# A change to a kernel

A Trainium2 kernel in raw Bass. Each change is traced through the code before it is run; then its result is given, and at the end why.

## The inputs

From the reference program:

~~~python
kernel_name = 'mk_gnn_ffn_d1_gnn_r8_6a3e82'
~~~

The reference program's inputs, by name, type and shape:

~~~text
x: float32 [6250, 256]
src: int32 [200000]
dst: int32 [200000]
edge_attr_16: float32 [200000, 16]
edge_attr_4: float32 [200000, 4]
L0_gnn_W_n: float32 [256, 256]
L0_gnn_attn_l: float32 [8, 32, 4]
L0_gnn_attn_r: float32 [8, 32, 4]
L0_gnn_attn_m: float32 [8, 16, 4]
L0_ffn_router_w: float32 [8, 256]
L0_ffn_w1: float32 [8, 682, 256]
L0_ffn_w2: float32 [8, 256, 682]
L0_ffn_w3: float32 [8, 682, 256]
~~~

## The kernel

This version passes the check below. Parts that the changes do not touch are left out, as marked.

~~~python
import concourse.bass as bass
from concourse import mybir
# ... lines 3 to 9 stand in the diff
ds = bass.ds
P = 128
NODES, DIM = 6250, 256
EDGES = 200000
HEADS, HDIM, T, F = 8, 32, 4, 16
HT = HEADS * T
EXPERTS, HID = 8, 682
# ... lines 17 to 25 left out
G = 2
ITEM = G * P
QI = 4
QT = QI * G
NI = 16
BT = NI * G
QUADS = NI // QI
BATCHES = -(-((EDGES + BLOCKS * (ITEM - 1)) // ITEM + 1) // NI)
ITEMS = BATCHES * NI
# ... lines 35 to 42 left out
HALF = HID // 2
W13 = 2 * HID
TILES = (2 * NODES + EXPERTS * (P - 1)) // P
CAP = ROWS + P
SPARE = EXPERTS * (CAP + P)
SLOTS = SPARE + 2 * P
RW = DIM + 4
# ... lines 50 to 62 stand in the diff
EARLY = 5
assert BLOCKS % BC == 0 and TILES % BC == 0
class Steps:
    def __init__(self, eng, sem):
        self.eng, self.sem, self.base = eng, sem, 0
    def __call__(self, ins):
        ins.then_inc(self.sem, 1)
# ... lines 70 to 83 left out
    dve.scalar_tensor_tensor(mv[:, :, 1], tmp[:, :, 1], 1.0 / DIM, tmp[:, :, 0], ALU.mult, ALU.add).then_inc(var_ok, 1)
    dve.wait_ge(var_ok, count)
def node_view(dram):
    return dram.rearrange("(b p) d -> p b d", p=P)
def gnn_moe_kernel(nc, x, src, dst, edge16, edge4, w_n, attn_l, attn_r, attn_m, router_w, w1, w2, w3, out):
    def dram(name, shape, dt=F32):
        return nc.dram_tensor(name, shape, dt, kind="Internal").ap()
# ... lines 91 to 97 stand in the diff
    slots_x = dram("slots_x", (SLOTS, RW))
    with ExitStack() as ctx:
        in_steps = []
        def sem(name, lasting=False):
            handle = nc.alloc_semaphore(name=name)
            if not lasting:
                in_steps.append(handle)
# ... lines 105 to 109 left out
        def sb(stack, name, shape, dt=F32):
            return stack.enter_context(nc.sbuf_tensor(name, shape, dt))
        def ps(stack, name, shape):
            return stack.enter_context(nc.psum_tensor(name, shape, F32))
        dve_step, act_step, pool_step = (sem(n, lasting=True) for n in ("dve_step", "act_step", "pool_step"))
        dve_steps = Steps(nc.vector, dve_step)
        tick = sem("tick", lasting=True)
        ident = sb(ctx, "ident", [P, P])
        ones = sb(ctx, "ones", [P, P])
# ... lines 119 to 125 stand in the diff
        def take(n, count):
            at = [work[:, taken[0] + c * n:taken[0] + (c + 1) * n] for c in range(count)]
            taken[0] += n * count
            assert taken[0] <= (BLOCKS + 1) * PW
            return at
        edges_ctx = ctx.enter_context(ExitStack())
        er = sb(edges_ctx, "er", [P, BLOCKS + 1, HT])
# ... lines 133 to 136 left out
        start_ctx = ctx.enter_context(ExitStack())
# ... lines 138 to 144 left out
        with ExitStack() as st:
# ... lines 146 to 166 left out
            ident_zero, consts, x_in, w_in, dst_in, dst_none = map(
                sem, ("ident_zero", "consts", "x_in", "w_in", "dst_in", "dst_none"))
# ... lines 169 to 172 left out
            with nc.Block() as block:
                @block.gpsimd
                def _(pool):
# ... lines 176 to 184 left out
                    pool.memset(cnt[:, 0:1], 0.0).then_inc(dst_none, 1)
                    pool.memset(ident[:, :], 0.0).then_inc(ident_zero, 1)
                    pool.memset(ones[:, :], 1.0).then_inc(consts, 1)
                    pool.iota(iota_row[:, :], pattern=[[1, P]], base=0, channel_multiplier=0,
                              allow_small_or_imprecise_dtypes=True).then_inc(consts, 1)
                    pool.iota(part[:, :], pattern=[[0, 1]], base=0, channel_multiplier=1,
                              allow_small_or_imprecise_dtypes=True).then_inc(consts, 1)
# ... lines 192 to 198 stand in the diff
                    sp.dma_start(dst_sb[0:1, 1:COLS + 1], dst[0:COLS].unsqueeze(0)).then_inc(dst_in, 16)
                    for lo, hi in ((1, 113), (113, EP)):
                        sp.dma_start(dst_sb[lo:hi, :], bass.AP(dst.tensor, lo * COLS - 1, [(COLS, hi - lo), (1, COLS + 1)])).then_inc(dst_in, 16)
                    xv = x[0:(BLOCKS - 1) * P, :].rearrange("(b p) d -> p b d", p=P)
                    sp.dma_start(xall[:, 0:BLOCKS - 1, :], xv).then_inc(x_in, 16)
                    sp.dma_start(wall[:, :, 0:DIM], w_n.rearrange("(k p) d -> p k d", p=P)).then_inc(w_in, 16)
                    sp.dma_start(rt_rows[:, :], router_w).then_inc(w_in, 16)
# ... lines 206 to 245 left out
                def _(act):
# ... lines 247 to 302 left out
                def _(dve):
# ... lines 304 to 349 left out
                            rows_out(b + u, u)
                    for b in range(BLOCKS - 3, BLOCKS):
                        if b + 2 < BLOCKS:
                            dve.wait_ge(xt_ps, b + 1)
                            norm(b + 2, b % 2)
                        dve.wait_ge(f_out[b % 2], (b - b % 2) * 8)
# ... lines 356 to 362 stand in the diff
                            last = pe.transpose(ps_w[:, k * DIM + m * P:k * DIM + (m + 1) * P],
                                                wall[:, m, k * P:(k + 1) * P], ident[:, :])
                    last.then_inc(wt_ps, 1)
                    for k in range(KC):
                        pe.transpose(ps_f[0][:, k * EXPERTS:(k + 1) * EXPERTS], rt_rows[:, k * P:(k + 1) * P],
                                     ident[0:EXPERTS, 0:EXPERTS])
# ... lines 369 to 375 left out
                    def turn(b, u):
                        pe.wait_ge(xn_ok, b + 1)
                        for k in range(KC):
                            last = pe.transpose(ps_t[u][:, k * P:(k + 1) * P],
                                                xn[:, u, k * P:(k + 1) * P], ident[:, :])
# ... lines 381 to 404 left out
        with ExitStack() as st:
# ... lines 406 to 432 left out
            with nc.Block() as block:
                @block.sync
                def _(sp):
# ... lines 436 to 447 left out
                def _(pool):
# ... lines 449 to 464 left out
                def _(dve):
# ... lines 466 to 469 left out
                    dve_steps(dve.tensor_scalar(steps_k[:, :], w_iota[:, :], float(ITEM), None, ALU.mult))
                    dve_steps(dve.tensor_scalar(passed[:, :], steps_k[0:BLOCKS, :], nblk[:, :], 0.0, ALU.is_lt, ALU.add,
                                                accum_out=nit[:, :]))
                    dve.scalar_tensor_tensor(dq[:, :], nit[:, :], -float(ITEM), nblk[:, :], ALU.mult, ALU.add).then_inc(nit_ok, 1)
# ... lines 474 to 482 left out
                    for g in range(2):
                        at = slice(g * HI, (g + 1) * HI)
                        dve_steps(dve.scalar_tensor_tensor(start_f[:, at], w_iota[0:1, at], float(ITEM), ps_b[0:1, g * 512:g * 512 + HI],
# ... lines 486 to 488 left out
                def _(pe):
# ... lines 490 to 503 left out
                    with pe.Fori(0, EXPERTS // 2) as i:
                        for u in range(2):
                            pe.wait_ge(wrow_in[u], i * 16 + 16)
                            for n, outs in enumerate(weight_turns(u)):
                                pe.wait_ge(turned_sb, i * (2 * TURNS) + (u * TURNS + n + 1))
                                tile = ps_wt[(u * TURNS + n) % 2]
                                for o, w, rows in outs:
                                    k = rows.shape[0]
                                    last = pe.transpose(tile[0:w, o:o + k], rows, ident[0:k, 0:k])
                                last.then_inc(turned, 1)
                @block.scalar
                def _(act):
# ... lines 516 to 525 left out
                                                    tile[:, :].rearrange("p (c d) -> p c d", c=2)[:, :, 0:DIM])
                                else:
                                    act.copy(w2o[u][:, c, :], tile[:, 0:DIM])
                                    last = act.copy(w2o[u][0:HLAST, c + 1, :], tile[0:HLAST, 512:512 + DIM])
                                last.then_inc(turned_sb, 1)
        start_ctx.close()
        with ExitStack() as st:
# ... lines 533 to 542 stand in the diff
            e16 = [sb(st, f"e16_{w}", [P, BT, F]) for w in range(2)]
            mask = [sb(st, f"mask{w}", [P, BT, T]) for w in range(2)]
            e16_t = [sb(st, f"e16_t{u}", [P, P]) for u in range(2)]
            hot_t = [sb(st, f"hot_t{u}", [P, QT, P]) for u in range(2)]
            hot = [sb(st, f"hot{u}", [P, QT, P]) for u in range(2)]
            neg_rel = [sb(st, f"neg_rel{w}", [P, BT]) for w in range(2)]
            neg_part = sb(st, "neg_part", [P, 1])
            term = sb(st, "term", [P, QT, HT])
            summed = sb(st, "summed", [P, BT, HEADS])
            score = sb(st, "score", [P, G, NI, HEADS])
            weight = sb(st, "weight", [P, BT, HEADS])
            top_t = sb(st, "top_t", [P, ITEM])
# ... lines 555 to 564 left out
            picked = sb(st, "picked", [P, 2, NI])
            carry = sb(st, "carry", [P, 2])
            less = sb(st, "less", [P, HEADS])
            scale = sb(st, "scale", [P, HEADS])
            ps_p = ps(st, "ps_p", [P, 512])
            ps_term = [ps(st, f"ps_term{u}", [P, 512]) for u in range(2)]
            ps_acc = [ps(st, f"ps_acc{u}", [P, 512]) for u in range(SUM_BANKS)]
# ... lines 572 to 578 stand in the diff
            drop_at = ps_l[:, 96:96 + HEADS]
            prep_at = ps_l[:, P:2 * P]
            def of_item(ap, u):
                return ap[:, u * G:(u + 1) * G, :]
            def in_tile(ap, j):
                return ap.rearrange("q (p j) -> q j p", j=G)[:, j, :]
            def tile_of(u, j):
                return u * G + j
            def in_ring(k):
                return k % ROW_ITEMS * G
            def one_ahead(i, w):
                return (i, 0) if w else (i - 1, 1)
            (prep_ok, stored, prep_ps, rows_ok, idx_ok, taken_ok, rel_ok, first_ok, far_ok, item_made, e16_ps, e16_sb, term_ps, term_used, scored, xs_ps,
             ends_ok, ends_ps, linked, carry_ps, tops_ok, back_ps, less_max, p_ok, exp_ok, less_ok, scale_ok, rescaled, msg_ok, square_ok, hot_ok,
             acc_done, added, e3_const) = map(sem, (
                 "prep_ok", "stored", "prep_ps", "rows_ok", "idx_ok", "taken_ok", "rel_ok", "first_ok", "far_ok", "item_made", "e16_ps", "e16_sb", "term_ps",
# ... lines 595 to 598 left out
            gathered = [sem(f"gathered{q}") for q in range(2 * QUADS)]
# ... lines 600 to 607 left out
            def is_batch(i, w, off=0):
                return not isinstance(i, int) or 0 <= i * 2 + w + off < BATCHES
            def quad(w, v, off):
                at = w * QUADS + v + off
                return at, at % (2 * QUADS), at // (2 * QUADS)
            def is_quad(i, at):
                return not isinstance(i, int) or 0 <= i * (2 * QUADS) + at < BATCHES * QUADS
            def item(w, v, u, off):
                at = w * NI + v * QI + u + off
                return at, at % (2 * NI)
# ... lines 618 to 623 left out
            with nc.Block() as block:
                @block.sync
                def _(sp):
                    def load_records(batch, w):
                        for u in range(NI):
                            k0 = sp.value_load(start_i[0:1, ds(batch * NI + u, 1)], min_val=0, max_val=EDGES)
                            sp.dma_start(of_item(rec[w], u).rearrange("p j c -> p (j c)"),
                                         rec_d[ds(k0, ITEM), :].rearrange("(p j) c -> p (j c)", j=G)).then_inc(rec_in[w], 16)
# ... lines 632 to 635 left out
                    def penalties(i, w):
                        after_apart(sp, pen_ok, batches(i, w, 1, 1))
                        sp.dma_start(pen_in_rows[:, :], pen_d[1 - w].unsqueeze(1).to_broadcast([NI, HEADS, ITEM])).then_inc(pen_in[1 - w], 16)
                    def targets(i, w):
                        after_apart(sp, item_made, batches(i, w, QUADS, QUADS))
# ... lines 641 to 643 left out
                        sp.dma_start(rel_d[w].rearrange("(t p) -> t p", p=P), rel_b[:, :]).then_inc(stored, 16)
                        sp.dma_start(pen_d[w].rearrange("i (j p) -> (i j) p", p=P), pen_s[BT:2 * BT, :]).then_inc(stored, 16)
                        wait_apart(sp, stored, batches(i, w, 32, 96), tick)
                        sp.dma_start(dst_row[w][:, :, :].rearrange("p t n -> p (t n)"), rel_d[w].partition_broadcast(P)).then_inc(dst_row_in[w], 16)
                    def slot(i, w):
                        if is_batch(i, w, 3):
                            records(i, w)
                        if is_batch(i, w, 1):
                            penalties(i, w)
                        if is_batch(i, w, 2):
# ... lines 654 to 656 left out
                    sp.wait_ge(rec_in[0], 16 * NI * (BATCHES // 2))
                @block.gpsimd
                def _(pool):
                    def slot(i, w):
                        if not is_batch(i, w):
                            return
                        wait_apart(pool, idx_ok, batches(i, w, 1, 1), tick)
                        for u in range(NI):
                            k = batches(i, w, NI, u)
                            after_apart(pool, acc_done, k - ROW_ITEMS + 1)
                            for j in range(G):
                                t = tile_of(u, j)
                                pool.indirect_dma_start(rows[:, in_ring(k) + j, :], None, table,
                                                        bass.IndirectOffsetOnAxis(ap=idx[w][:, t:t + 1], axis=0)).then_inc(
                                                            gathered[w * QUADS + u // QI], 16)
                    all_slots(slot)
                @block.tensor
                def _(pe):
                    def turn_e16(i, at, s, r):
                        k1 = i * (2 * QUADS) + (at + 1)
                        pe.wait_ge(taken_ok, (i + r) * 2 + (s // QUADS + 1))
                        after(pe, e16_sb, k1 - 1)
                        pe.transpose(e16_at, e16[s // QUADS][:, s % QUADS * QT:(s % QUADS + 1) * QT, :].rearrange("p t f -> p (t f)"),
                                     ident[:, :]).then_inc(e16_ps, 1)
                    def edge_terms(i, at, s):
                        k1 = i * (2 * QUADS) + (at + 1)
                        pe.wait_ge(e16_sb, k1)
                        after(pe, term_used, k1 - 2)
                        pe.matmul(ps_term[s % 2][:, 0:QT * HT], e16_t[s % 2][:, :], bm[:, :, :].rearrange("p t d -> p (t d)"), start=True, stop=False).then_inc(edges_ps, 1)
                        pe.wait_ge(item_made, k1)
                    def right_terms(i, at, s, u):
                        b = pe.value_load(blk_i[0:1, ds(i * (2 * NI) + (at * QI + u), 1)], min_val=0, max_val=BLOCKS)
# ... lines 689 to 692 left out
                        if u == QI - 1:
                            last.then_inc(term_ps, 1)
                    def sums(i, at, m):
                        k1 = i * (2 * NI) + (at + 1)
                        if m % NI == 0:
                            pe.wait_ge(exp_ok, i * 2 + (at // NI + 1))
                        pe.wait_ge(msg_ok, k1)
                        pe.wait_ge(hot_ok, i * (2 * QUADS) + (at // QI + 1))
                        after(pe, added, k1 - SUM_BANKS)
                        for j in range(G):
                            last = pe.matmul(ps_acc[(k1 - 1) % SUM_BANKS][:, 0:PW], hot[m // QI % 2][:, m % QI * G + j, :], rows[:, in_ring(i * (2 * NI) + at) + j, 0:PW],
                                             start=(j == 0), stop=(j == G - 1))
                        last.then_inc(acc_done, 1)
                    def turn_scores(i, w):
                        after(pe, less_max, batches(i, w, 1))
                        wait_apart(pe, scored, batches(i, w, 1, 1), tick)
                        for j in range(G):
                            last = pe.transpose(in_tile(x_at, j), score[:, j, :, :].rearrange("p i h -> p (i h)"), ident[:, :])
                        last.then_inc(xs_ps, 1)
                    def item_ends(i, w):
                        if is_batch(i, w, 2):
                            pe.wait_ge(rows_ok, batches(i, w, 1, 3))
                        wait_apart(pe, ends_ok, batches(i, w, 1, 1), tick)
                        pe.matmul(ends_at, head_sel[:, :], ends[:, :, :], start=True, stop=True).then_inc(ends_ps, 1)
# ... lines 717 to 720 left out
                        pe.matmul(drop_at, ones[:, :], drop_d[:, :], start=True, stop=True).then_inc(carry_ps, 1)
                    def back(i, w):
                        wait_apart(pe, tops_ok, batches(i, w, 1, 1), tick)
                        for j in range(G):
                            last = pe.transpose(back_at[:, j * P:(j + 1) * P], in_tile(top_t[:, :], j), ident[:, :])
                        last.then_inc(back_ps, 1)
# ... lines 727 to 733 stand in the diff
                            at3, s3, r3 = quad(w, v, E16_AHEAD)
                            for u in range(QI):
                                if is_quad(i, at1):
                                    if u == 0:
                                        edge_terms(i, at1, s1)
                                    right_terms(i, at1, s1, u)
                                at, m = item(w, v, u, -SUM_LAG)
                                if is_item(i, at):
# ... lines 742 to 756 stand in the diff
                def _(act):
                    def copy_e16(i, at, s):
                        k1 = i * (2 * QUADS) + (at + 1)
                        act.wait_ge(e16_ps, k1)
                        after(act, edges_ps, k1 - 2)
                        act.copy(e16_t[s % 2][:, :], e16_at).then_inc(e16_sb, 1)
                    def compare(i, at, s, r):
                        k1 = i * (2 * QUADS) + (at + 1)
                        act.wait_ge(dst_row_in[s // QUADS], (i + r) * 16 + 16)
                        after(act, term_ps, k1 - 2)
                        act.activation(hot_t[s % 2][:, :, :], dst_row[s // QUADS][:, s % QUADS * QT:(s % QUADS + 1) * QT, :], ACT.Square,
                                       bias=neg_part[:, 0:1]).then_inc(far_ok, 1)
                    def mark(i, at, s):
                        k1 = i * (2 * QUADS) + (at + 1)
                        act.wait_ge(far_ok, k1)
                        act.activation(hot_t[s % 2][:, :, :], hot_t[s % 2][:, :, :], ACT.Relu, bias=1.0, scale=-1.0).then_inc(item_made, 1)
                    def squares(i, at, m):
                        k1 = i * (2 * NI) + (at + 1)
                        if m % NI == 0:
                            act.wait_ge(rel_ok, i * 2 + (at // NI + 1))
                        after(act, acc_done, k1 - 2 * QI)
                        for j in range(G):
                            t = tile_of(m % NI, j)
                            act.activation(hot[m // QI % 2][:, t % QT, :], iota_row[:, :], ACT.Square, bias=neg_rel[m // NI][:, t:t + 1]).then_inc(square_ok, 1)
                    def one_hot(i, at, s):
                        k1 = i * (2 * QUADS) + (at + 1)
                        act.wait_ge(square_ok, i * (2 * QUADS * QT) + (at + 1) * QT)
                        act.activation(hot[s % 2][:, :, :], hot[s % 2][:, :, :], ACT.Relu, bias=1.0, scale=-1.0).then_inc(hot_ok, 1)
                    def exp_batch(i, w):
# ... lines 786 to 789 left out
                        n = min(BT, ROW_ITEMS * G - at)
                        for lo, hi, to in ((0, n, at), (n, BT, 0)):
# ... lines 792 to 799 left out
                    def turn_penalties(i, w):
                        act.wait_ge(pen_in[w], i * 16 + 16)
                        after(act, tops_ok, batches(i, w, 1))
                        act.copy(pen_t[:, 0:ITEM].rearrange("q (p j) -> q p j", j=G),
                                 pen_in_rows[:, :].rearrange("q (j p) -> q p j", j=G)).then_inc(pen_ok, 1)
                    def unpack(i, w):
                        act.wait_ge(rec_in[w], i * (16 * NI) + 32 * NI)
                        after(act, term_used, batches(i, w, QUADS, QUADS))
                        after(act, e16_ps, batches(i, w, QUADS, QUADS))
                        act.copy(mask[w][:, :, :], rec[w][:, :, RC - F - T:RC - F])
                        act.copy(e16[w][:, :, :], rec[w][:, :, RC - F:RC]).then_inc(taken_ok, 1)
# ... lines 811 to 837 stand in the diff
                @block.vector
                def _(dve):
                    step = dve_steps
                    dve.tensor_scalar(neg_part[:, :], part[:, :], -1.0, None, ALU.mult).then_inc(e3_const, 1)
                    for w in range(2):
                        step(dve.memset(prep_f[w][:, :], 0.0))
                    step(dve.memset(pen_t[:, ITEM:ITEM + 1], 0.0))
                    heads_of = ident[:, :].rearrange("p (i h) -> p h i", h=HEADS)
                    items_of = ident[:, :].rearrange("p (i h) -> p i h", h=HEADS)
# ... lines 847 to 849 left out
                    step(dve.tensor_copy(head_sel_t[:, :, :], ident[:, 0:HEADS].unsqueeze(1).to_broadcast([P, NI, HEADS])))
# ... lines 851 to 856 left out
                    def prepare(i, w):
                        dve.wait_ge(rec_in[w], i * (16 * NI) + 32 * NI)
                        after(dve, prep_ps, batches(i, w, 1, 1))
                        of_items = base[:, ds(batches(i, w, NI, 2 * NI), NI)]
                        dve.tensor_tensor(prep_f[w][:, 0:BT].rearrange("p (i j) -> p i j", j=G), rec[w][:, :, 1].rearrange("p (i j) -> p i j", j=G),
                                          of_items.unsqueeze(2).to_broadcast([P, NI, G]), ALU.subtract)
                        dve.tensor_copy(prep_f[w][:, BT:2 * BT], rec[w][:, :, 2]).then_inc(prep_ok, 1)
                    def take_prep(i, w):
                        dve.wait_ge(prep_ps, batches(i, w, 1, 3))
                        after(dve, stored, batches(i, w, 32, 64))
                        dve.tensor_scalar(rel_b[:, :], prep_at[0:BT, :], float(P), None, ALU.min)
                        dve.tensor_copy(pen_s[BT:2 * BT, :], prep_at[BT:2 * BT, :]).then_inc(rows_ok, 1)
                    def take_idx(i, w):
                        dve.tensor_copy(idx[w][:, :], rec[w][:, :, 0]).then_inc(idx_ok, 1)
                    def relate(i, w):
                        after(dve, hot_ok, batches(i, w, QUADS, -QUADS))
                        dve.wait_ge(prep_ok, batches(i, w, 1, 1))
                        dve.tensor_scalar(neg_rel[w][:, :], prep_f[w][:, 0:BT], -1.0, None, ALU.mult).then_inc(rel_ok, 1)
                    def first_node(i, w):
                        dve.wait_ge(dst_row_in[w], i * 16 + 16)
                        after(dve, less_ok, batches(i, w, 1))
                        dve.tensor_tensor(first[:, :], dst_row[w][:, 0, 0:1], part[:, :], ALU.is_equal).then_inc(first_ok, 1)
                    def left_and_right(i, w, v):
                        k1, s = i * (2 * QUADS) + (w * QUADS + v + 1), w * QUADS + v
                        dve.wait_ge(term_ps, k1)
                        dve.wait_ge(gathered[s], i * (16 * QT) + 16 * QT)
                        z = ps_term[s % 2][:, 0:QT * HT].rearrange("p (t d) -> p t d", t=QT)
                        at = in_ring(batches(i, w, NI, v * QI))
# ... lines 885 to 887 left out
                        dve.wait_ge(term_used, k1)
                        step(dve.tensor_reduce(summed[:, v * QT:(v + 1) * QT, :],
                                               term[:, :, :].rearrange("p t (h d) -> p t h d", h=HEADS), AX.X, ALU.add))
                    def scores(i, w):
                        for j in range(G):
                            s2 = summed[:, :, :].rearrange("p (i j) h -> p j i h", j=G)[:, j, :, :]
                            last = dve.scalar_tensor_tensor(score[:, j, :, :], s2, SLOPE, s2, ALU.mult, ALU.max)
                        last.then_inc(scored, 1)
                    def whole_items(i, w):
                        dve.wait_ge(pen_ok, batches(i, w, 1, 1))
                        step(dve.tensor_reduce(whole[:, :], pen_t[:, 0:ITEM], AX.X, ALU.min))
                        dve.tensor_scalar(ends[:, 2, :], item_sel[:, :], whole[:, :], None, ALU.mult)
                        step(dve.tensor_scalar(head_pen[:, :], item_sel[:, :], pen_t[:, 0:1], None, ALU.mult))
                    def item_tops(i, w):
                        dve.wait_ge(xs_ps, batches(i, w, 1, 1))
                        step(dve.tensor_tensor_scan(x_at, pen_t[:, 0:ITEM], x_at, -BIG, ALU.add, ALU.max))
                        step(dve.tensor_tensor_scan(top_t[:, ::-1], pen_t[:, 1:ITEM + 1][:, ::-1], x_at[:, ::-1], -BIG, ALU.add, ALU.max))
                        dve.tensor_scalar(ends[:, 0, :], item_sel[:, :], x_at[:, ITEM - 1:ITEM], None, ALU.mult)
                        dve.scalar_tensor_tensor(ends[:, 1, :], item_sel[:, :], top_t[:, 0:1], head_pen[:, :], ALU.mult, ALU.add).then_inc(ends_ok, 1)
                    def link(i, w):
                        dve.wait_ge(ends_ps, batches(i, w, 1, 1))
                        at = ends_at[0:HEADS, :, :]
                        dve.tensor_copy(whole_h[:, :], at[:, 2, :])
                        step(dve.tensor_copy(links[0:HEADS, 0:1], links[0:HEADS, NI:NI + 1]))
                        dve.tensor_tensor_scan(links[0:HEADS, 1:NI + 1], whole_h[:, :], at[:, 0, :], links[0:HEADS, 0:1], ALU.add, ALU.max)
                        step(dve.tensor_tensor_scan(links[0:HEADS, 17:17 + NI][:, ::-1], whole_h[:, ::-1], at[:, 1, :][:, ::-1], -BIG, ALU.add, ALU.max))
                        step(dve.tensor_scalar(drop[0:HEADS, :], links[0:HEADS, 0:1], links[0:HEADS, 17:18], 0.0, ALU.subtract, ALU.min))
                        dve.tensor_scalar(drop_d[:, :], ident[:, 0:HEADS], drop[:, :], None, ALU.mult).then_inc(linked, 1)
                    def tops(i, w):
                        dve.wait_ge(carry_ps, batches(i, w, 1, 1))
                        dve.wait_ge(first_ok, batches(i, w, 1, 1))
                        after(dve, scale_ok, batches(i, w, 1))
                        dve.tensor_scalar(less[:, :], drop_at, first[:, :], None, ALU.mult).then_inc(less_ok, 1)
                        step(dve.tensor_tensor(picked[:, :, :], carry_at, item_sel[:, :].unsqueeze(1).to_broadcast([P, 2, NI]), ALU.mult))
                        step(dve.tensor_reduce(carry[:, :], picked[:, :, :], AX.X, ALU.add))
                        step(dve.tensor_tensor_scan(x_at, pen_t[:, 0:ITEM], x_at, carry[:, 0:1], ALU.add, ALU.max))
                        dve.tensor_tensor_scan(top_t[:, ::-1], pen_t[:, 1:ITEM + 1][:, ::-1], x_at[:, ::-1], carry[:, 1:2],
                                               ALU.add, ALU.max).then_inc(tops_ok, 1)
                    def below_top(i, w):
                        dve.wait_ge(back_ps, batches(i, w, 1))
                        after(dve, exp_ok, batches(i, w, 1, -1))
                        dve.tensor_tensor(weight[:, :, :].rearrange("p (i j) h -> p j i h", j=G), score[:, :, :, :],
                                          back_at.rearrange("p (j i h) -> p j i h", j=G, h=HEADS), ALU.subtract).then_inc(less_max, 1)
# ... lines 931 to 936 left out
                    def add(i, at, m):
                        k1 = i * (2 * NI) + (at + 1)
                        b = dve.value_load(blk_i[0:1, ds(i * (2 * NI) + at, 1)], min_val=0, max_val=BLOCKS)
                        so_far = acc[:, ds(b, 1), :, :].rearrange("p a h d -> p (a h) d")
                        after(dve, added, k1 - 1)
                        if m % NI == 0:
                            n1 = i * 2 + (at // NI + 1)
# ... lines 944 to 951 stand in the diff
                        for v in range(QUADS):
                            for u in range(QI):
                                at, m = item(w, v, u, -ADD_LAG)
                                if is_item(i, at):
                                    add(i, at, m)
# ... lines 957 to 990 stand in the diff
        w13 = sb(ctx, "w13", [P, EXPERTS, KC * W13])
        tile_expert = sb(ctx, "tile_expert", [1, TILES], I32)
        tile_row = sb(ctx, "tile_row", [1, TILES], I32)
        tile_rank = sb(ctx, "tile_rank", [P, TILES])
        with ExitStack() as st:
            wide = [P, BC, EXPERTS]
# ... lines 997 to 1014 left out
            chosen = sb(st, "chosen", [P, EXPERTS, BC])
            within = sb(st, "within", [P, EXPERTS, BC])
            so_far = [sb(st, f"so_far{u}", [P, EXPERTS, BC]) for u in range(2)]
            carry_on = sb(st, "carry_on", [P, EXPERTS, BC])
            none = sb(st, "none", [P, EXPERTS, 1])
            slots_f = sb(st, "slots_f", [P, 2, BC])
# ... lines 1021 to 1026 stand in the diff
            tiles = sb(st, "tiles", [P, EXPERTS])
            tend = sb(st, "tend", [P, EXPERTS])
            skip = sb(st, "skip", [1, EXPERTS])
            tau = sb(st, "tau", [P, TILES])
            past = sb(st, "past", [P, TILES, EXPERTS])
            texp = sb(st, "texp", [P, TILES])
            row_f = sb(st, "row_f", [1, TILES])
# ... lines 1034 to 1040 left out
            (r_const, x_zero, x2_ok, stats_ok, var_ok, std_ok, xn_ok, xt_ps, xt_sb, l_ps, less_ok, exp_done, pick_ok, slot_ps, slot_used, row_ok,
             count_ps, pad_ok, pads_out, dummy_out) = map(sem, (
                 "r_const", "x_zero", "x2_ok", "stats2_ok", "var2_ok", "std2_ok", "xn2_ok", "xt2_ps", "xt2_sb", "l_ps", "less_top", "exp_done", "pick_ok",
# ... lines 1044 to 1054 left out
            with nc.Block() as block:
                @block.gpsimd
                def _(pool):
                    pool.iota(rank[:, :], pattern=[[-1, EXPERTS]], base=EXPERTS, channel_multiplier=0,
                              allow_small_or_imprecise_dtypes=True).then_inc(r_const, 1)
                    pool.iota(first_row[:, :], pattern=[[CAP, EXPERTS]], base=0, channel_multiplier=0,
                              allow_small_or_imprecise_dtypes=True).then_inc(r_const, 1)
                    pool.iota(token[:, :], pattern=[[P, BLOCKS]], base=0, channel_multiplier=1,
                              allow_small_or_imprecise_dtypes=True).then_inc(r_const, 1)
# ... lines 1064 to 1069 stand in the diff
                    pool.wait_ge(pool_step, 2)
                    pool.affine_select(out=not_above[:, :], in_=not_above[:, :], compare_op=ALU.is_ge, fill=-1.0, base=-1,
                                       pattern=[[1, P]], channel_multiplier=-1).then_inc(r_const, 1)
                    for b in range(BLOCKS):
                        g, j = divmod(b, BC)
                        pool.wait_ge(row_ok, g + 1)
                        for k in range(2):
# ... lines 1077 to 1081 left out
                def _(sp):
                    def load(g):
                        lo, hi = g * BC, (g + 1) * BC
                        if g == GROUPS - 1:
                            sp.wait_ge(x_zero, 1)
                            sp.dma_start(xg[g % RING][0:LAST, BC - 1, :], x[(BLOCKS - 1) * P:NODES, :]).then_inc(x_in[g % RING], 16)
                            hi -= 1
# ... lines 1089 to 1096 stand in the diff
                        sp.wait_ge(x2_ok, g + 1)
                        sp.dma_start(x2_dram[g * BC * P:(g + 1) * BC * P, :].rearrange("(b p) d -> p b d", p=P), xg[g % RING][:, :, :]).then_inc(x2_out[g % RING], 16)
                        if g + RING < GROUPS:
                            sp.wait_ge(xn_ok, (g + 1) * BC)
                            sp.wait_ge(x2_out[g % RING], 16 * (g // RING + 1))
                            load(g + RING)
                    sp.wait_ge(pad_ok, 1)
# ... lines 1104 to 1111 left out
                def _(act):
# ... lines 1113 to 1149 left out
                def _(pe):
                    def turn(b):
# ... lines 1152 to 1154 left out
                        for k in range(KC):
                            last = pe.transpose(ps_t[b % 2][:, k * P:(k + 1) * P], row[b // BC % RING][:, b % BC, k * P:(k + 1) * P], ident[:, :])
# ... lines 1157 to 1172 left out
                    def turn_weights(n):
                        pe.wait_ge(wrow_in[n % W_RING], 32 * (n // W_RING + 1))
                        for k in range(KC):
                            if n or k:
                                pe.wait_ge(w_sb, KC * n + k)
                            for c in range(HCH):
                                w = P if c < HCH - 1 else HLAST
                                last = pe.transpose(ps_w13[:, c * P:c * P + w], wrow[n % W_RING][0:w, c, k * P:(k + 1) * P], ident[0:w, 0:w])
# ... lines 1181 to 1196 left out
                def _(dve):
# ... lines 1198 to 1254 left out
                    def send(g):
# ... lines 1256 to 1270 left out
                        dve.wait_ge(slot_used, g + 1)
                        dve.tensor_tensor(pick1[:, :, :], pick1[:, :, :], slot[:, :, :], ALU.mult)
                        step(dve.tensor_tensor(pick2[:, :, :], pick2[:, :, :], slot[:, :, :], ALU.mult))
                        dve.tensor_reduce(slots_f[:, 0, :], pick1[:, :, :], AX.X, ALU.add)
                        step(dve.tensor_reduce(slots_f[:, 1, :], pick2[:, :, :], AX.X, ALU.add))
                        if last:
# ... lines 1277 to 1283 stand in the diff
                    for g in range(GROUPS):
                        choose(g)
                        if g + 1 < GROUPS:
                            normal(g + 1)
                        send(g)
                        if g == GROUPS - 1 - RING:
# ... lines 1290 to 1316 left out
        with ExitStack() as st:
# ... lines 1318 to 1343 left out
            with nc.Block() as block:
                @block.sync
                def _(sp):
# ... lines 1347 to 1361 left out
                def _(pool):
# ... lines 1363 to 1369 left out
                def _(act):
# ... lines 1371 to 1398 left out
                def _(dve):
# ... lines 1400 to 1429 left out
                def _(pe):
                    def turn(i, v):
                        pe.wait_ge(xs_in[v], i * 16 + 16)
                        for k in range(KC):
                            last = pe.transpose(ps_t[:, k * P:(k + 1) * P], xs[v][:, k * P:(k + 1) * P], ident[:, :])
# ... lines 1435 to 1442 left out
                    def turn_h(v):
                        for c in range(HCH):
                            w = min(P, HID - c * P)
                            last = pe.transpose(ps_g[0:w, ht_at(c):ht_at(c) + P], hs[v][:, c * P:c * P + w], ident[:, :])
# ... lines 1447 to 1509 left out
~~~

## The check

Each version is built for the chip and then run in the instruction-level simulator with its race detector on. The run must end, and the outputs must be finite and agree with the reference within bounds. A version can fail by a data race, a semaphore race, a deadlock, NaN or inf, wrong values, a read of memory that it has not written, or a refusal by the build. The simulator fills memory that was never written with NaN and refuses most reads of bytes that still belong to an earlier tile.

## Change 1, to the kernel above

~~~diff
--- before.py
+++ after.py
@@ -3,7 +3,7 @@
 from contextlib import ExitStack
 F32 = mybir.dt.float32
 I32 = mybir.dt.int32
-BF16 = mybir.dt.bfloat16
+U8 = mybir.dt.uint8
 ALU = mybir.AluOpType
 ACT = mybir.ActivationFunctionType
 AX = mybir.AxisListType
@@ -50,13 +50,15 @@
 RING = 3
 W_RING = 2
 ROUNDS = BATCHES // 2
-LAG = 22
-SUM_LAG = 24
-ADD_LAG = 27
+HOT_LAG = 24
+LAG = 27
+SUM_LAG = 29
+ADD_LAG = 32
 SUM_BANKS = 4
 E16_STEP = 1
+E16_BANK = (E16_STEP - SUM_LAG) % SUM_BANKS
 E16_AHEAD = 3
-ROW_ITEMS = 36
+ROW_ITEMS = 40
 assert ROUNDS * 2 == BATCHES and EP * COLS == EDGES and PAD >= ITEM + 1 and NI * HEADS == P
 BC = 7
 GROUPS = BLOCKS // BC
@@ -91,7 +93,7 @@
     table = dram("table", (ROWS, FD))
     rec_d = dram("rec_d", (EDGES + PAD, RC))
     blk_d = dram("blk_d", (ITEMS,))
-    rel_d = [dram(f"rel_d{w}", (NI * ITEM,), BF16) for w in range(2)]
+    rel_d = [dram(f"rel_d{w}", (NI * ITEM,), U8) for w in range(2)]
     pen_d = [dram(f"pen_d{w}", (NI, ITEM)) for w in range(2)]
     w2_t = dram("w2_t", (EXPERTS, P, HCH, DIM))
     x2_dram = dram("x2_dram", (ROWS + P, DIM))
@@ -119,7 +121,6 @@
         iota_row = sb(ctx, "iota_row", [P, P])
         part = sb(ctx, "part", [P, 1])
         rt = sb(ctx, "rt", [P, KC, EXPERTS])
-        zero_row = sb(ctx, "zero_row", [P, DIM])
         acc = sb(ctx, "acc", [P, BLOCKS + 1, HEADS, HDIM + 1])
         work = acc[:, :, :, :].rearrange("p b h d -> p (b h d)")
         taken = [0]
@@ -192,7 +193,6 @@
                     pool.wait_ge(ident_zero, 1)
                     pool.affine_select(out=ident[:, :], in_=ident[:, :], compare_op=ALU.not_equal, fill=1.0,
                                        base=0, pattern=[[-1, P]], channel_multiplier=1).then_inc(consts, 1)
-                    pool.memset(zero_row[:, :], 0.0).then_inc(consts, 1)
                 @block.sync
                 def _(sp):
                     sp.wait_ge(dst_none, 3)
@@ -356,7 +356,7 @@
                         rows_out(b, b % 2)
                 @block.tensor
                 def _(pe):
-                    pe.wait_ge(consts, 5)
+                    pe.wait_ge(consts, 4)
                     pe.wait_ge(w_in, 16 * 26)
                     for k in range(KC):
                         for m in range(KC):
@@ -533,10 +533,10 @@
             rows = sb(st, "rows", [P, ROW_ITEMS * G, FD])
             idx = [sb(st, f"idx{w}", [P, BT], I32) for w in range(2)]
             rec = [sb(st, f"rec{w}", [P, BT, RC]) for w in range(2)]
-            prep_f = [sb(st, f"prep_f{w}", [P, P]) for w in range(2)]
-            rel_b = sb(st, "rel_b", [BT, P], BF16)
+            prep_f = [sb(st, f"prep_f{w}", [P, 2 * BT]) for w in range(2)]
+            rel_b = sb(st, "rel_b", [BT, P], U8)
             pen_s = sb(st, "pen_s", [2 * BT, P])
-            dst_row = [sb(st, f"dst_row{w}", [P, BT, P], BF16) for w in range(2)]
+            dst_row = [sb(st, f"dst_row{w}", [P, BT, P], U8) for w in range(2)]
             first = sb(st, "first", [P, 1])
             pen_in_rows = sb(st, "pen_in_rows", [P, ITEM])
             pen_t = sb(st, "pen_t", [P, ITEM + 1])
@@ -572,7 +572,7 @@
             ps_l = ps(st, "ps_l", [P, 512])
             x_at = ps_l[:, ITEM:2 * ITEM]
             back_at = x_at
-            e16_at = ps_acc[E16_STEP][:, 512 - P:512]
+            e16_at = ps_acc[E16_BANK][:, 512 - P:512]
             p_at = ps_p[:, 0:BT * HEADS].rearrange("p (e h) -> p e h", h=HEADS)
             ends_at = ps_l[:, 0:3 * NI].rearrange("p (c i) -> p c i", i=NI)
             carry_at = ps_l[:, 64:64 + 2 * NI].rearrange("p (c i) -> p c i", i=NI)
@@ -727,7 +727,7 @@
                     def turn_prep(i, w):
                         after(pe, less_ok, batches(i, w, 1))
                         wait_apart(pe, prep_ok, batches(i, w, 1, 3), tick)
-                        pe.transpose(prep_at, prep_f[w][:, :], ident[:, :]).then_inc(prep_ps, 1)
+                        pe.transpose(prep_at[0:2 * BT, :], prep_f[w][:, :], ident[:, :]).then_inc(prep_ps, 1)
                     def slot(i, w):
                         for v in range(QUADS):
                             at1, s1, r1 = quad(w, v, 1)
@@ -742,15 +742,15 @@
                                     sums(i, at, m)
                                 if u == E16_STEP and is_quad(i, at3):
                                     turn_e16(i, at3, s3, r3)
-                                if v == 2 and u == 2 and is_batch(i, w, 2):
+                                if v == 2 and u == 3 and is_batch(i, w, 2):
                                     turn_prep(i, w)
-                                if v == QUADS - 1 and u == 1 and is_batch(i, w):
+                                if v == 3 and u == 2 and is_batch(i, w):
                                     turn_scores(i, w)
-                                if v == QUADS - 1 and u == 3 and is_batch(i, w):
-                                    item_ends(i, w)
                                 if v == 0 and u == 1 and is_batch(i, w, -1):
+                                    item_ends(*one_ahead(i, w))
+                                if v == 1 and u == 0 and is_batch(i, w, -1):
                                     carries(*one_ahead(i, w))
-                                if v == 0 and u == 3 and is_batch(i, w, -1):
+                                if v == 1 and u == 3 and is_batch(i, w, -1):
                                     back(*one_ahead(i, w))
                     all_slots(slot)
                 @block.scalar
@@ -811,27 +811,26 @@
                     def slot(i, w):
                         for v in range(QUADS):
                             at2, s2, r2 = quad(w, v, 2)
-                            at3, s3, _ = quad(w, v, -5)
+                            at3, s3, _ = quad(w, v, -HOT_LAG // QI)
                             at4, s4, _ = quad(w, v, E16_AHEAD)
                             for u in range(QI):
-                                at, m = item(w, v, u, -5 * QI)
+                                at, m = item(w, v, u, -HOT_LAG)
                                 if is_item(i, at):
                                     squares(i, at, m)
-                                if v == 1 and u == 1 and is_batch(i, w, -1):
+                                if v == 2 and u == 2 and is_batch(i, w, -1):
                                     exp_batch(i, w)
-                                if v == 1 and u == 2 and is_batch(i, w, -1):
+                                if v == 2 and u == 3 and is_batch(i, w, -1):
                                     scales(i, w)
-                                if v == 1 and u == 3 and is_batch(i, w):
+                                if v == 2 and u == 1 and is_batch(i, w):
                                     turn_penalties(i, w)
-                                if u == 1 and is_quad(i, at2):
+                                if u == 2 and is_quad(i, at2):
                                     compare(i, at2, s2, r2)
-                                if u == 2 and is_quad(i, at2):
                                     mark(i, at2, s2)
                                 if u == QI - 1 and is_quad(i, at4):
                                     copy_e16(i, at4, s4)
                                 if u == QI - 1 and is_quad(i, at3):
                                     one_hot(i, at3, s3)
-                                if v == QUADS - 1 and u == 1 and is_batch(i, w, 2):
+                                if v == QUADS - 1 and u == 3 and is_batch(i, w, 2):
                                     unpack(i, w)
                     act.wait_ge(e3_const, 1)
                     all_slots(slot)
@@ -944,8 +943,8 @@
                             dve.wait_ge(scale_ok, n1)
                             dve.tensor_tensor(so_far, so_far, scale[:, :].unsqueeze(2).to_broadcast([P, HEADS, HDIM + 1]), ALU.mult).then_inc(rescaled, 1)
                             dve.wait_ge(rescaled, n1)
-                        if at % SUM_BANKS == E16_STEP:
-                            dve.wait_ge(e16_sb, min((k1 - 1) // QI + SUM_LAG // QI + E16_AHEAD + 1, BATCHES * QUADS))
+                        if (k1 - 1) % SUM_BANKS == E16_BANK:
+                            dve.wait_ge(e16_sb, min((k1 - 1 + SUM_LAG - E16_STEP) // QI + E16_AHEAD + 1, BATCHES * QUADS))
                         dve.wait_ge(acc_done, k1)
                         dve.tensor_tensor(so_far, so_far, ps_acc[(k1 - 1) % SUM_BANKS][:, 0:PW].rearrange("p (h d) -> p h d", h=HEADS), ALU.add).then_inc(added, 1)
                     def slot(i, w):
@@ -957,34 +956,29 @@
                                 at, m = item(w, v, u, -LAG)
                                 if is_item(i, at):
                                     weigh(i, at, m)
-                                if u == 0 and is_batch(i, w):
+                                if u == 1 and is_batch(i, w):
                                     left_and_right(i, w, v)
-                                if v == 0 and is_batch(i, w, -1):
-                                    if u == 0:
-                                        link(*one_ahead(i, w))
-                                    if u == 2:
-                                        tops(*one_ahead(i, w))
-                                if v == 0 and u == 3 and is_batch(i, w):
+                                if v == 0 and u == 0 and is_batch(i, w, -1):
+                                    item_tops(*one_ahead(i, w))
+                                if v == 0 and u == 3 and is_batch(i, w, -1):
+                                    link(*one_ahead(i, w))
+                                if v == 1 and u == 2 and is_batch(i, w, -1):
+                                    tops(*one_ahead(i, w))
+                                if v == 2 and u == 1 and is_batch(i, w, -1):
+                                    below_top(i, w)
+                                if v == 2 and u == 0 and is_batch(i, w):
                                     first_node(i, w)
-                                if v == 1 and u == 0:
+                                    relate(i, w)
+                                if v == 2 and u == 2 and is_batch(i, w, 2):
+                                    prepare(i, w)
+                                if v == QUADS - 1 and u == 0:
                                     if is_batch(i, w):
-                                        relate(i, w)
-                                    if is_batch(i, w, -1):
-                                        below_top(i, w)
-                                if v == 2:
-                                    if u == 1 and is_batch(i, w, 2):
-                                        prepare(i, w)
-                                    if u == 2 and is_batch(i, w):
                                         whole_items(i, w)
-                                    if u == 3 and is_batch(i, w, 2):
+                                    if is_batch(i, w, 2):
                                         take_prep(i, w)
-                                if v == QUADS - 1 and u == 0 and is_batch(i, w, 2):
-                                    take_idx(i, w)
-                                if v == QUADS - 1 and is_batch(i, w):
-                                    if u == 0:
-                                        scores(i, w)
-                                    if u == 2:
-                                        item_tops(i, w)
+                                        take_idx(i, w)
+                                if v == QUADS - 1 and u == 1 and is_batch(i, w):
+                                    scores(i, w)
                     all_slots(slot)
         edges_ctx.close()
         clear_sems()
@@ -1021,6 +1015,7 @@
             slots = sb(st, "slots", [P, 2, BLOCKS], I32)
             not_above = sb(st, "not_above", [P, P])
             pad = sb(st, "pad", [P, RW])
+            zero_row = sb(st, "zero_row", [P, DIM])
             pad_row = sb(st, "pad_row", [1, EXPERTS], I32)
             count = sb(st, "count", [P, EXPERTS])
             tiles_i = sb(st, "tiles_i", [P, EXPERTS], I32)
@@ -1064,6 +1059,7 @@
                     pool.iota(tau[:, :], pattern=[[1, TILES]], base=0, channel_multiplier=0,
                               allow_small_or_imprecise_dtypes=True).then_inc(r_const, 1)
                     pool.memset(pad[:, 0:DIM + 3], 0.0).then_inc(r_const, 1)
+                    pool.memset(zero_row[:, :], 0.0).then_inc(r_const, 1)
                     pool.iota(pad[:, DIM + 3:RW], pattern=[[0, 1]], base=ROWS, channel_multiplier=1,
                               allow_small_or_imprecise_dtypes=True).then_inc(r_const, 1)
                     pool.memset(not_above[:, :], 0.0).then_inc(pool_step, 1)
@@ -1089,8 +1085,8 @@
                         sp.dma_start(xg[g % RING][:, 0:hi - lo, :], x[lo * P:hi * P, :].rearrange("(b p) d -> p b d", p=P)).then_inc(x_in[g % RING], 16)
                     for g in range(RING):
                         load(g)
+                    sp.wait_ge(r_const, 8)
                     sp.dma_start(x2_dram[ROWS:ROWS + P, :], zero_row[:, :]).then_inc(dummy_out, 16)
-                    sp.wait_ge(r_const, 7)
                     sp.dma_start(slots_x[EXPERTS * CAP:EXPERTS * CAP + EXPERTS * P, :].rearrange("(a p) d -> p a d", p=P),
                                  pad[:, :].unsqueeze(1).to_broadcast([P, EXPERTS, RW])).then_inc(dummy_out, 16)
                     for g in range(GROUPS):
@@ -1277,7 +1273,7 @@
                             step(dve.tensor_tensor(slots_f[:, :, :], slots_f[:, :, :], real[:, :].unsqueeze(1).to_broadcast([P, 2, BC]), ALU.mult))
                             step(dve.tensor_tensor(slots_f[:, :, :], slots_f[:, :, :], spare[:, :, :], ALU.add))
                         dve.tensor_copy(slots[:, :, cb], slots_f[:, :, :]).then_inc(row_ok, 1)
-                    dve.wait_ge(r_const, 7)
+                    dve.wait_ge(r_const, 8)
                     sum_up(0)
                     normal(0)
                     sum_up(1)
~~~

### Trace

1. The hunks, in the diff's order.
- Dtypes: `BF16` becomes `U8`.
- Lags: `HOT_LAG` 24 is new, `LAG` 22→27, `SUM_LAG` 24→29, `ADD_LAG` 27→32, `ROW_ITEMS` 36→40. `E16_BANK` is new.
- `rel_d`, `rel_b` and `dst_row` become uint8; `prep_f` becomes [128, 2*BT].
- `zero_row` leaves the lasting context and the first block; `consts` 5→4.
- `e16_at` moves to `ps_acc[E16_BANK]`; the prep transpose writes 64 partitions of `ps_l`.
- PE slot: `turn_prep`, `turn_scores`, `item_ends`, `carries` and `back` move.
- ACT slot: squares, exp, scales, penalties, compare/mark, one_hot and unpack move.
- `add`: a new bank test and a new `e16_sb` count.
- DVE slot: everything but `add` and `weigh` moves.
- `zero_row` reappears in the router stage; `r_const` 7→8.

2. Constants. BT is 32 and QT is 8. With 49 blocks, (200000 + 49·255)//256 + 1 = 831 items, so BATCHES is 52 and there are 832 items. `in_ring(k)` takes k modulo 40, and list indices use `(k1 - 1) % SUM_BANKS`, so `i` is a Python number there and the new test `(k1 - 1) % SUM_BANKS == E16_BANK` is an ordinary comparison. The last add, item 831, falls at step 863, the last step of slot 53. The old lag put it at 858, in the same slot, so the extent of `all_slots` need not grow.

3. Does uint8 hold the values? `rel_b` is `min(prep, 128)`, and 0 to 128 fits. Both DMA sides of `rel_d` are uint8. ScalarE Square and VectorE `is_equal` read it as a stream input and compute in fp32. The values in pad records come from omitted lines. No failure is shown here.

4. Does the smaller prep transpose cover its readers? `prepare` fills columns 0:32 and 32:64. The transpose gives partitions 0:64, and `take_prep` reads `[0:BT]` and `[BT:2 * BT]`. It does.

5. Space: `rows` grows by 8·FD·4 bytes. FD is in an omitted line. Savings are 8192 (`dst_row`), 512 (`prep_f`), 128 (`rel_b`) and 1024 (`zero_row`), 9856 in all. That pays for FD up to 308. `rows[..., 0:PW]` with PW = 8·33 = 264, plus 32 terms, would suggest 296, but the line is not printed.

6. Bank sharing of `e16_at`. `E16_BANK` = (1−29)%4 = 0. At step s with u=1, PE sums item s−29 into bank (s−29)%4 = 0, then transposes into columns 384:512 of that bank. Can VectorE read it while PE or ScalarE uses it? For item n=0, PE runs at s=29, where the quad is 7, so `turn_e16` handles quad 10 and its count is 11. `add` waits for (0+28)//4+3+1 = 11. For n=400 the wait is 428//4+4 = 111, matching quad 107+3. Near the end `min` holds it at 208.

7. The first sum into bank 0 has no earlier `added` to wait for. Could it meet `copy_e16` of quad 9, transposed at s=25? `sums` waits for `hot_ok` 1. ScalarE runs `copy_e16` of quad 9 and then `one_hot` of quad 0, both at s=27. ScalarE is strict FIFO, so the copy lies before that increment. Closed by `pe.wait_ge(hot_ok, ...)`.

8. `ps_l` is one bank. In slot C the chain is `item_tops` (C−1) → `item_ends` by `ends_ok`, `link` by `ends_ps`, `carries`, `tops` by `carry_ps`, `back` by `tops_ok`, `below_top` by `back_ps`. Then `turn_prep` waits for `prep_ok`, incremented by `prepare` at (2,2), after `below_top` at (2,1). `turn_scores` waits for `scored`, incremented at (3,1), after `take_prep` at (3,0). Each change of accessor has a wait; the inside of `carries` is partly omitted.

9. Deadlock by steps. Mark of quad q runs at quad step q−2, right terms at q−1, `left_and_right` at q with u=1. Squares of item k need item k−8 summed (PE step k+21, ScalarE step k+24). `exp_batch` at (2,2) follows `below_top` at (2,1). The last weigh of batch C−2 is step 16C+10, also (2,2), and the first weigh of C−1 is 16C+11. `scales` at 16C+11 precedes the rescale at 16C+16. A gather of item k needs item k−40 summed, at step k−11. No printed wait points forward.

10. `relate` at (2,0) rewrites `neg_rel[w]`, waiting for `hot_ok` 4C−4. The last such one_hot, quad 4C−5, runs at quad step 4C+1, u=3, one step earlier. `first_node` reads `dst_row[w]` at (2,0), before `take_prep` at (3,0) makes the next rows. Both hold.

11. `take_idx` is next. It is `dve.tensor_copy(idx[w][:, :], rec[w][:, :, 0]).then_inc(idx_ok, 1)`, with no wait of its own. In slot C it writes indices of batch C+2 into `idx[w]`, the buffer from which Pool gathers batch C: `bass.IndirectOffsetOnAxis(ap=idx[w][:, t:t + 1], axis=0)`. What tells VectorE that those gathers have read it?

12. The only printed VectorE wait on gathers is in `left_and_right`: `dve.wait_ge(gathered[s], i * (16 * QT) + 16 * QT)`. For v=3 it covers items 12 to 15. Before the change, `left_and_right` ran at u=0 and `take_idx` at v=3, u=0, later in the same step, so this wait came first. Now `left_and_right` runs at `u == 1`, while `take_idx` stays at `v == QUADS - 1 and u == 0`. The wait comes after the write.

13. Trip in slot 0 (i=0, w=0). By (3,0) VectorE has waited for `gathered[0]`, `[1]` and `[2]` at 128. `idx[0][:, 24:32]`, read by the eight gathers of items 12 to 15, is covered only by `gathered[3]`, awaited at (3,1). `take_idx` overwrites all 32 columns first. A middle slot, C=20, is the same with i=10: `gathered[3]` reaches 1408 only in the later wait. In the last two slots with batches `take_idx` does not run.

14. Could another wait supply the order? `pen_ok` comes from ScalarE and the penalty rows. `prep_ps` comes from PE, whose term work uses `er` and records; its sums are of items about 29 steps back. `stored` comes from SP stores. `acc_done` concerns older items. `term_ps` for quad 3 is not a gather. Pool waits on `idx_ok` for batch C, already given in slot C−2, and on `acc_done`; it holds nothing against VectorE. No edge leads from the quad-3 gathers to `take_idx`. The Trainium skill states that engines run independently and that unsynchronised access to one memory is a hazard.

15. The remainder. `r_const` has eight printed increments, and SP and VectorE wait for 8. SP now waits before reading `zero_row`, which orders the moved memset. `consts` has four increments, and PE waits for 4. Other waiters on either, if there are any, are in omitted lines.

16. Ranking. The one fault shown is `take_idx` overwriting `idx[w]` unordered with Pool's reads for the last quad of the batch, from slot 0 on and on any schedule, since no path orders them. Stale or wrong gathered rows would be its later effect. The forecast is a data race in SBUF on `idx`.

Verdict before the run: it fails with a data race (chance of passing: 5 in 100).

### Result

The version failed with a data race.

~~~text
RaceCondition: Single-core race (core 0)
WRITE(idx0) without proper synchronization with prior op READ(idx0) that updates gathered3 to 16, but this WRITE only waited on gathered3 >= 0.
Prior Instruction I-13803 :  PL DMACopy out=[dt.float32@rows_set+7104:[[23680, 128], [1, 296]]] in=[dt.float32@table_set:[[296, 6272], [1, 296]], dt.int32@idx0_set+24:[[32, 128], [1, 1]], R[Pool_last_index_13801]] queue=qPoolDynamic mode=Copy oob_is_err=True cce_op=AluOpType.bypass single_packet=False ant_dge_precooked=False  update:S[gathered3]+=16
Current Instruction I-46788 : DVE TensorCopy out=[dt.int32@idx0_set:[[32, 128], [1, 32]]] in=[dt.float32@rec0_set:[[768, 128], [24, 32]]]  update:S[idx_ok]++1
~~~

## Trying a fix

Steps 11 to 13 found this fault. WRITE(idx0) is `take_idx`; READ(idx0) at offset 24 is the gather that raises gathered3 to 16. A repair must put the write after the quad-3 wait already in `left_and_right`; placing it behind that call needs no new semaphore.

~~~diff
--- before.py
+++ after.py
@@ -977,7 +977,8 @@
                                     if is_batch(i, w, 2):
                                         take_prep(i, w)
-                                        take_idx(i, w)
                                 if v == QUADS - 1 and u == 1 and is_batch(i, w):
                                     scores(i, w)
+                                if v == QUADS - 1 and u == 1 and is_batch(i, w, 2):
+                                    take_idx(i, w)
                     all_slots(slot)
         edges_ctx.close()
~~~

At (3,1) `left_and_right` has waited for all eight increments of the last quad, and earlier calls covered the other quads, so all 32 columns are free. `idx_ok` keeps its count, and Pool needs it only two slots later. No tile grows. The remaining risk is a second fault hidden by this early race, in `exp_batch`, `weigh` or another left-out line; the printed waits show none. Chance of passing: 83 in 100.

The patched version passed the check.

The run confirms that with `take_idx` behind the v=3 call of `left_and_right` the race is gone; it was not run on a chip. The patch cures the fault: the write now waits for the reads. It gives up only the early place: the index write and `idx_ok` now also follow the quad-3 waits and `scores`. The try's "must" was too strict: a wait inside `take_idx` on the last quad's `gathered` semaphore, for the same count, would also order the write; that was not run. One `take_idx` serves both buffers, and the printed lines show no other place to mend. The change's hunks passed together; none was tested alone.

## Why change 1 failed

What protected `idx[w]` before the change was the order of calls on VectorE. `left_and_right` at `u == 0` came ahead of `take_idx` in the same step, so a wait written for another buffer also guarded this write. Moving one call and leaving the other took that away.

The rule comes from the message and the Trainium skill (architecture page): engines run independently, and unsynchronised access to the same memory is a hazard. A chip could gather rows of the last quad of batch C by batch C+2's indices; not run there.

The trace in hindsight. The forecast before the first run was right, and by the reported cause. Steps 11 to 13 decided it. Step 1 is false in two details: it says that everything in the VectorE slot but `add` and `weigh` moves, yet `take_idx` stays at v=3, u=0, as step 12 rightly says and on which the fault rests; and of `compare` and `mark` on ScalarE only `compare` moves, while `mark` stays at `u == 2`. The message settles FD, left open in step 5: 296, so `rows` grows by 8·296·4 = 9472 bytes against 9856 saved. Step 3 (pad values), step 8 (inside of `carries`) and step 15 (other waiters) rested partly on left-out lines; the patched version keeps those changes and passes, which settles them for the simulator only.

To carry over. When calls move within a software-pipelined slot, check for each buffer overwrite without its own wait which earlier call on that engine supplied the wait, and whether it still comes first.
